# A change to a kernel

A Trainium2 kernel in Tile for eight cores. Each change is traced through the code before it is run; then its result is given, and at the end why.

## The inputs

From the reference program:

~~~python
kernel_name = 'mk_sandwich_d1_jaxref_r8_72153a'
~~~

The reference program's inputs, by name, type and shape, before any split over the cores:

~~~text
L0_attn_x: bfloat16 [2, 2048, 128]
L0_attn_wq: bfloat16 [128, 1024]
L0_attn_wk_down: bfloat16 [128, 64]
L0_attn_wv_down: bfloat16 [128, 64]
L0_attn_wk_up: bfloat16 [32, 128]
L0_attn_wv_up: bfloat16 [32, 128]
L0_attn_wo: bfloat16 [1024, 128]
L0_ffn_w1_w: bfloat16 [512, 128]
L0_ffn_w1_s: bfloat16 [512]
L0_ffn_w2_w: bfloat16 [512, 128]
L0_ffn_w2_s: bfloat16 [512]
L0_ffn_h1_w: bfloat16 [512, 512]
L0_ffn_h1_s: bfloat16 [512]
L0_ffn_h2_w: bfloat16 [512, 512]
L0_ffn_h2_s: bfloat16 [512]
L0_ffn_w3_w: bfloat16 [128, 512]
L0_ffn_w3_s: bfloat16 [128]
~~~

## The kernel

This version passes the check below. Parts that the changes do not touch are left out, as marked.

~~~python
import numpy as np
import concourse.bass as bass
import concourse.tile as tile
from concourse import mybir
from concourse.libnrt import PhysicalAddress, get_dma_mask_from_physical, logical_to_physical_core_id
ACT = mybir.ActivationFunctionType
ALU = mybir.AluOpType
F32 = mybir.dt.float32
BF16 = mybir.dt.bfloat16
EPS = 1e-5
SCALE = 128.0 ** -0.5
MASKED = -1e30
DEN_MIN, DEN_MAX = 1e-20, 1e20
def _mask(src, dst):
    return 0xFFFF if src == dst else get_dma_mask_from_physical(src, dst)
def _phys(arm, r):
    return logical_to_physical_core_id(arm.logical - arm.logical % 8 + r, arm.node_id_4)
def root_of(arm):
    dst = _phys(arm, 0)
    return PhysicalAddress.from_phys(dst, node_id=arm.node_id_4), _mask(_phys(arm, arm.logical % 8), dst)
def total_inc(arm):
# ... lines 22 to 27 stand in the diff
    out = outs[0]
    x = ins["L0_attn_x"]
    import contextlib
    ENG = [mybir.EngineType.PE, mybir.EngineType.Activation, mybir.EngineType.DVE, mybir.EngineType.Pool, mybir.EngineType.SP]
    st = contextlib.ExitStack()
    with st:
        cp = st.enter_context(tc.sbuf_pool(name="const", bufs=1))
        wk = st.enter_context(tc.sbuf_pool(name="work", bufs=2))
        pp = st.enter_context(tc.sbuf_pool(name="probs", bufs=6))
        ps_stack = contextlib.ExitStack()
        ps_v = st.enter_context(tc.psum_pool(name="ps_v", bufs=1))
        ps_m = st.enter_context(tc.psum_pool(name="ps_m", bufs=3))
        ps_s = ps_stack.enter_context(tc.psum_pool(name="ps_s", bufs=2))
# ... lines 41 to 43 left out
            return ps_m.tile(shape, dt, name="misc", tag="misc")
# ... lines 45 to 58 left out
        wn, sc = {}, {}
        for n in ("w1", "w2", "h1", "h2"):
            sc[n] = const([128, 4], BF16, f"{n}s")
            nc.sync.dma_start(out=sc[n][:], in_=ins[f"L0_ffn_{n}_s"].rearrange("(p t) -> p t", t=4))
# ... lines 63 to 68 left out
        for n in ("w1", "w2", "h1", "h2"):
# ... lines 70 to 74 left out
        order = tc.manual_schedule(engines={mybir.EngineType.PE, mybir.EngineType.Activation,
                                            mybir.EngineType.DVE, mybir.EngineType.Pool})
        order.__enter__()
        heat_ps = ps_v.tile([128, 512], F32, name="pv")
        def heat(k, n=512):
            for _ in range(k):
                PE.matmul(heat_ps[:, 0:n].rearrange("p (a q) -> p a q", q=128), lhsT=ident[:],
                          rhs=ident[:, None, :].to_broadcast([128, n // 128, 128]), start=True, stop=True)
# ... lines 83 to 94 left out
        gat = const([128, 4, 8, 128], BF16, "gat")
        res = const([128, 4, 128], BF16, "res")
        den_ok = const([128, 4, 8], BF16, "den_ok")
        ones = const([128, 1], BF16, "ones")
        n_ok = const([1, 1], mybir.dt.int32, "n_ok")
        V.memset(ident[:], 1.0)
        V.memset(epst[:], EPS)
        S.activation(warm[:, 0:1], epst[:], ACT.Sqrt)
        G.affine_select(out=ident[:], in_=ident[:], compare_op=ALU.is_equal, fill=0.0,
# ... lines 104 to 106 left out
        G.memset(ones[:], 1.0)
# ... lines 108 to 110 left out
        cidx = V.snap(V.partition_id() % 4, min_val=0, max_val=3)
        def late_consts():
            G.memset(wqk[:].bitcast(F32), 0.0)
            for j in range(4):
                G.memset(VL[j][:, :, :, 32:33], 1.0)
            for cp_ in range(4):
                blk = mask4[32 * cp_:32 * cp_ + 32]
                G.affine_select(out=blk, in_=blk, compare_op=ALU.is_ge, fill=MASKED,
                                base=-cp_, pattern=[[1, 4], [0, 4], [4, 32]], channel_multiplier=-4)
        def late_memsets():
            for t in range(1, 4):
                G.memset(dg[1][t][:].bitcast(F32)[:, :, :, 0:16 * t], 0.0)
        def gat_memset(j):
            G.memset(gat[:, j].bitcast(F32), 0.0)
# ... lines 125 to 131 left out
        def wku_trans():
            t = misc([128, 512], BF16)
            PE.transpose(t[:, 0:32], wku[:], ident[0:32, 0:32])
            S.copy(wkuT[:], t[:, 0:32])
        wqk_ps = []
        def wqk_mm(g):
            if g == 0:
                wqk_ps.append(misc([128, 2, 4, 32], F32))
# ... lines 140 to 146 left out
        wT = {n: const([128, 4, 128], BF16, f"{n}T") for n in ("w1", "w2", "w3")}
        for n in ("h1", "h2"):
            wT[n] = const([128, 4, 4, 128], BF16, f"{n}T")
        dg3 = const([128, 128], BF16, "dg_w3")
        cen = const([128, 128], BF16, "cen_w3")
        w2sh = const([128, 4], BF16, "w2sh")
        def scale_w(n, ts=range(4)):
            if n == "w3":
                G.tensor_tensor(dg3[:], ident[:], s3[:].to_broadcast([128, 128]), op=ALU.mult)
                G.memset(cen[:], -1.0 / 128)
                G.tensor_tensor(cen[:], cen[:], s3[:].to_broadcast([128, 128]), op=ALU.mult)
                return
            if n == "w2" and 0 in ts:
                G.tensor_scalar(w2sh[:], sc[n][:], 0.5, None, op0=ALU.mult)
            sv = w2sh if n == "w2" else sc[n]
            for t in ts:
                G.tensor_tensor(wn[n][:, t, :], wn[n][:, t, :], sv[:, t:t + 1].to_broadcast([128, wn[n].shape[2]]),
                                op=ALU.mult)
        st0 = [const([128, 4, 6], F32, f"stt{j}") for j in range(4)]
        mv0 = [const([128, 4, 2], F32, f"mv0{j}") for j in range(4)]
        r0 = [const([128, 4], F32, f"r0{j}") for j in range(4)]
        xns = [const([128, 4, 128], BF16, f"xn{j}") for j in range(4)]
        xqTs = [const([128, 128], BF16, f"xqT{j}") for j in range(4)]
        xnTs = [const([128, 4, 4, 32], BF16, f"xnT{j}") for j in range(4)]
        def bn(j, cs):
# ... lines 172 to 176 left out
        def sqrt_rstd(j):
            S.activation(r0[j][:], mv0[j][:, :, 1], ACT.Sqrt, bias=epst[:, 0:1])
        def norm(j):
            for c in range(4):
                V.tensor_scalar(xns[j][:, c, :], x_sb[j][:, c, :], mv0[j][:, c, 0:1], r0[j][:, c:c + 1],
                                op0=ALU.subtract, op1=ALU.mult)
# ... lines 183 to 195 left out
        def qproj(j, split=False):
            qp = misc([128, 4, 128], F32)
            qb = misc([128, 4, 128], F32) if split else qp
# ... lines 199 to 202 left out
        def put_qt(j, qp, qb):
            if qp is not qb:
                S.copy(QT[j][:, 2:4], qb[:, 2:4])
# ... lines 206 to 216 left out
        def pool_rstd(j):
            e = wk.tile([128, 4], F32, name="e_ln0")
            V.tensor_scalar(e[:], mv0[j][:, :, 1], EPS, None, op0=ALU.add)
            G.tensor_tensor(r0[j][:], e[:], nhalf[:], op=ALU.pow)
# ... lines 221 to 223 left out
        hA = [hA01[:, :, 0], hA01[:, :, 1]] + [const([128, 4, 128], BF16, f"hA{j}")[:] for j in (2, 3)]
        hG = {}
        tail_pool = []
        def big():
            return tail_pool[0].tile([128, 4, 128], F32, name="big")
        def shifted_layer(fb):
# ... lines 230 to 251 left out
            def rstd(var, nm):
                r = new([128, 1], F32, nm)
                S.activation(r[:], var, ACT.Sqrt, bias=epst[:, 0:1])
# ... lines 255 to 265 left out
            with tc.For_i(0, 4) as j:
# ... lines 267 to 284 left out
                V.tensor_scalar(hi[:], mx[:], -1.0, None, op0=ALU.mult)
# ... lines 286 to 294 left out
                pvt = ps_v.tile([128, 512], F32, name="pv")
                pv = pvt[:, 0:264].rearrange("p (h e) -> p h e", h=8)
                for k in range(4):
                    for t in range(4):
                        P = pp.tile([128, 2, 4, 128], BF16, name="P")
# ... lines 300 to 309 left out
                rc, on = new([128, 8], F32, "rcf"), new([128, 8, 32], BF16, "onf")
# ... lines 311 to 321 left out
                x2, xf = new([128, 128], F32, "x2f"), new([128, 128], BF16, "xff")
                V.scalar_tensor_tensor(x2[:], ap_[:], r[:, 0:1], Xj[:], op0=ALU.mult, op1=ALU.add)
                mv, r = moments(x2[:], "b")
                V.tensor_scalar(xf[:], x2[:], mv[:, 0:1], r[:, 0:1], op0=ALU.subtract, op1=ALU.mult)
# ... lines 326 to 329 left out
                pa, pb = big(), big()
                for t in range(4):
                    PE.matmul(pa[:, t], lhsT=wT["w1"][:, t], rhs=xT[:], start=True, stop=True)
                    PE.matmul(pb[:, t], lhsT=wT["w2"][:, t], rhs=xT[:], start=True, stop=True)
                th, h = new([128, 4, 128], F32, "thf"), new([128, 4, 128], BF16, "hf")
                S.activation(th[:], pa[:], ACT.Tanh, scale=0.5)
                V.scalar_tensor_tensor(th[:], th[:], 1.0, pa[:], op0=ALU.add, op1=ALU.mult)
                V.tensor_tensor(h[:], th[:], pb[:], op=ALU.mult)
                for n in ("h1", "h2"):
                    ph = misc([128, 4, 128], F32)
                    mm4(ph, wT[n], h)
                    S.activation(h[:], ph[:], ACT.Gelu)
                pf = misc([128, 128], F32)
                for ti in range(4):
                    PE.matmul(pf[:], lhsT=h[:, ti], rhs=wT["w3"][:, ti], start=(ti == 0), stop=(ti == 3))
                r = moments(pf[:], "c")[1]
                V.scalar_tensor_tensor(res[:, bass.ds(j, 1)].rearrange("p o d -> p (o d)"), pf[:], r[:, 0:1], x2[:],
                                       op0=ALU.mult, op1=ALU.add)
# ... lines 348 to 353 left out
        N = len(steps)
        sps, Ps, pvs, ons = {}, {}, {}, {}
        def emit_s(n):
            j, jk, t, diag, first, last = steps[n]
            q0 = 32 * t if diag else 0
            w = 4 * (128 - q0)
            sps[n] = ps_s.tile([128, 2, 512], F32, name="sps")
            if diag:
                for g in range(2):
                    PE.matmul(sps[n][:, g, 0:w].rearrange("k (r q) -> k r q", r=4)[:, :, 0:32], lhsT=ident[:],
                              rhs=mask[:], start=True, stop=False, skip_group_check=True)
            for g in range(2):
                PE.matmul(sps[n][:, g, 0:w], lhsT=KT[jk][64 * g:64 * g + 64, t * 128:(t + 1) * 128],
                          rhs=QT[j][64 * g:64 * g + 64, :, q0:128], start=not diag, stop=True,
                          skip_group_check=diag)
        def emit_exp(n):
            j, jk, t, diag, first, last = steps[n]
            q0 = 32 * t if diag else 0
            w = 4 * (128 - q0)
            P = dg[j % 2][t] if diag else pp.tile([128, 2, 4, 128], BF16, name="P")
            Ps[n] = P
            S.activation(P[:, :, :, q0:128], sps[n][:, :, 0:w].rearrange("k g (r q) -> k g r q", r=4),
                         ACT.Exp, scale=SCALE)
        def emit_pv(n):
            j, jk, t, diag, first, last = steps[n]
            if first:
                pvs[j] = ps_v.tile([128, 512], F32, name="pv")
            pvt = pvs[j]
            pv = pvt[:, 0:264].rearrange("p (h e) -> p h e", h=8)
            for h in range(8):
                g, r = h // 4, h % 4
                PE.matmul(pv[:, h, :], lhsT=Ps[n][:, g, r, :], rhs=VL[jk][:, t, g, :],
                          start=(first and h == 0), stop=last, skip_group_check=True)
        def emit_dummy(j, k):
            PE.matmul(pvs[j][:, 264:512].rearrange("p (a q) -> p a q", a=2)[:, 0:k], lhsT=ident[:],
                      rhs=ident[:, None, 0:124].to_broadcast([128, k, 124]), start=False, stop=True, skip_group_check=True)
        def emit_on(j):
            pv = pvs[j][:, 0:264].rearrange("p (h e) -> p h e", h=8)
            rc = wk.tile([128, 8], F32, name="rc")
            V.reciprocal(rc[:], pv[:, :, 32])
            on = const([128, 8, 32], BF16, f"on{j}")
            V.tensor_tensor(on[:], pv[:, :, 0:32], rc[:, :, None].to_broadcast([128, 8, 32]), op=ALU.mult)
            ons[j] = on
        def emit_ok(j):
            pv = pvs[j][:, 0:264].rearrange("p (h e) -> p h e", h=8)
            big_enough = wk.tile([128, 8], BF16, name="big_enough")
            V.tensor_scalar(big_enough[:], pv[:, :, 32], DEN_MIN, None, op0=ALU.is_ge)
            V.scalar_tensor_tensor(den_ok[:, j], pv[:, :, 32], DEN_MAX, big_enough[:], op0=ALU.is_le, op1=ALU.mult)
# ... lines 402 to 407 left out
        heat(6)
# ... lines 409 to 418 left out
        S.activation(r1[:], mv1[:, 1:2], ACT.Sqrt, bias=epst[:, 0:1])
        S.copy(wqT[:, 0:4, :], t0[:])
        S.activation(warm[:, 1:2], epst[:], ACT.Exp)
# ... lines 422 to 424 left out
        heat(1, 256)
        wqk_mm(0)
        tp = trans(0)
        V.tensor_scalar(xq1[:], own(1), mv1[:, 0:1], r1[:, 0:1], op0=ALU.subtract, op1=ALU.mult)
        V.tensor_copy(xqTs[0][:], tp[:, bass.ds(cidx, 1), :].rearrange("p o q -> p (o q)"))
        wqk_mm(1)
        heat(2)
        V.tensor_copy(xnTs[0][:], tp[:].rearrange("d c (t p) -> d t c p", t=4))
        qq = qproj(0, True)
        kp = kproj(0)
        heat(1)
        put_qt(0, *qq)
        S.copy(KT[0][:, 0:128], kp[:, 0:128])
        V.tensor_copy(KT[0][:, 128:512], kp[:, 128:512])
        t1o = misc([128, 128], BF16)
        PE.transpose(t1o[:], xq1[:], ident[:])
# ... lines 441 to 507 stand in the diff
                env[key] = f(*a)
            return go
        def ln0_ops(j, nm, src, after, prio, fin_dur, fin, give=None):
            v, r = const([128, 1], F32, f"v{nm}{j}"), const([128, 1], F32, f"r{nm}{j}")
            sq = const([128, 129], BF16, f"sq{nm}{j}")
            k = f"{nm}{j}"
            op("sq" + k, "A", 250, lambda: S.activation(sq[:], src(), ACT.Square, scale=128 ** -0.5, accum_out=v[:]), after, prio)
            op("pw" + k, "G", 505, lambda: G.tensor_tensor(r[:], v[:], nhalf[:, 0:1], op=ALU.pow), ["sq" + k], prio)
            env["r", k] = r
            return op("fin" + k, "D", fin_dur, lambda: fin(v, r), ["pw" + k], prio, give=give)
        def eps_col(key):
            env[key] = misc([128, 512], F32)
            V.memset(env[key][:, 128:129], (128 * EPS) ** 0.5)
        def ln_ops(j, nm, src, after, prio, fin_dur, fin, give=None):
# ... lines 522 to 524 left out
            op("bn" + k, "D", 202, lambda: V.bn_stats(s6[:], src()), after, prio)
            op("ag" + k, "D", 75, lambda: V.bn_aggr(mv[:], s6[:]), ["bn" + k], prio)
            op("ep" + k, "D", 70, lambda: V.tensor_scalar(e[:], mv[:, 1:2], EPS, None, op0=ALU.add), ["ag" + k], prio)
            op("pw" + k, "G", 505, lambda: G.tensor_tensor(r[:], e[:], nhalf[:, 0:1], op=ALU.pow), ["ep" + k], prio)
            return op("fin" + k, "D", fin_dur, lambda: fin(mv, r), ["pw" + k], prio, give=give)
        def chunk_ops(j, dq, dk, own=False):
            if True:
                for c in range(4):
                    op(f"bn{j}{c}", "D", 202, lambda c=c: bn(j, [c]), prio=dq - 5)
                op(f"ag{j}", "D", 300, lambda: aggr(j), [f"bn{j}{c}" for c in range(4)], dq - 4)
                op(f"e0{j}", "D", 71, lambda: V.tensor_scalar(r0[j][:], mv0[j][:, :, 1], EPS, None, op0=ALU.add),
                   [f"ag{j}"], dq - 4)
                op(f"pw{j}", "G", 983, lambda: G.tensor_tensor(r0[j][:], r0[j][:], nhalf[:], op=ALU.pow), [f"e0{j}"], dq - 4)
            for c in range(4):
                op(f"nm{j}{c}", "D", 223,
                   lambda c=c: V.tensor_scalar(xns[j][:, c, :], x_sb[j][:, c, :], mv0[j][:, c, 0:1], r0[j][:, c:c + 1],
                                               op0=ALU.subtract, op1=ALU.mult), [f"pw{j}"], dq - 3)
            op(f"tr{j}", "P", 270, keep(f"tr{j}", trans, j), [f"nm{j}{c}" for c in range(4)], dq - 2, take=["misc"])
            if not own:
                op(f"xq{j}", "D", 131, lambda: V.tensor_copy(
                    xqTs[j][:], env[f"tr{j}"][:, bass.ds(cidx, 1), :].rearrange("p o q -> p (o q)")), [f"tr{j}"], dq - 2)
                op(f"q{j}", "P", 264, keep(f"q{j}", lambda: qproj(j)[0]), [f"xq{j}"], dq - 1, take=["misc"])
                op(f"Q{j}", "D", 600, lambda: V.tensor_copy(QT[j][:], env[f"q{j}"][:]), [f"q{j}"], dq - 1, give=["misc"])
            op(f"xn{j}", "D", 331, lambda: V.tensor_copy(
                xnTs[j][:], env[f"tr{j}"][:].rearrange("d c (t p) -> d t c p", t=4)),
               [f"tr{j}"] + ([] if own else [f"xq{j}"]), dk - 3, give=["misc"])
            op(f"k{j}", "P", 264, keep(f"k{j}", kproj, j), [f"xn{j}"], dk - 1, take=["misc"])
            op(f"K{j}", "D", 600, lambda: V.tensor_copy(KT[j][:], env[f"k{j}"][:]), [f"k{j}"], dk - 1, give=["misc"])
            op(f"v{j}", "P", 140, keep(f"v{j}", vproj, j), [f"xn{j}"], dk, take=["misc"])
            op(f"V{j}", "D", 331, lambda: put_vl(j, env[f"v{j}"]), [f"v{j}"], dk, give=["misc"])
        op("q1", "P", 264, keep("q1", lambda: qproj(1)[0]), prio=.2, take=["misc"])
        op("Q1", "D", 600, lambda: V.tensor_copy(QT[1][:], env["q1"][:]), ["q1"], .2, give=["misc"])
        op("v0", "P", 140, keep("v0", vproj, 0), prio=.5, take=["misc"])
        op("V0", "D", 331, lambda: put_vl(0, env["v0"]), ["v0"], 1.5, give=["misc"])
# ... lines 559 to 561 left out
        def wvo_t():
            env["wvot"] = misc([128, 512], BF16)
            PE.transpose(env["wvot"][:, 0:32], wvu[:], ident[0:32, 0:32])
        def wvo_mm():
            t = env["wvom"] = misc([128, 2, 128], F32)
# ... lines 567 to 570 left out
        op("wvot", "P", 70, wvo_t, prio=8, take=["misc"], ready=10500)
        op("wvoT", "D", 85, lambda: V.tensor_copy(wvuT[:], env["wvot"][:, 0:32]), ["wvot"], 8, give=["misc"])
        op("wvom", "P", 270, wvo_mm, ["wvoT"], 9, take=["misc"], ready=12200)
        op("wvor", "D", 331, lambda: V.tensor_reduce(wvo_m[:], env["wvom"][:], axis=mybir.AxisListType.X, op=ALU.add),
           ["wvom"], 10)
        op("wvos", "D", 70, lambda: V.tensor_scalar(wvo_m[:], wvo_m[:], -1.0 / 128, None, op0=ALU.mult), ["wvor"], 10)
        for g in range(2):
            op(f"wvo{g}", "D", 258, lambda g=g: V.tensor_scalar(wvo[:, g, :], env["wvom"][:, g, :], wvo_m[:, g:g + 1], None,
                                                               op0=ALU.add), ["wvos"] + (["wvo0"] if g else []), 10,
               give=["misc"] if g else None)
        def scale_ops(n, prio, dur, ready):
            names = []
            for t in range(4):
                names.append(op(f"sc{n}{t}", "G", dur, lambda t=t: scale_w(n, [t]), prio=prio, ready=ready))
            return names
        def tr_w(n, ti=None):
            def go():
                t = env[n, ti] = misc([128, 4, 128], BF16)
                for to in range(4):
                    s = wn[n][:, to, :]
                    if ti is not None:
                        s = s.rearrange("o (p t) -> o t p", t=4)[:, ti, :]
                    PE.transpose(t[:, to, :], s, ident[:])
            return go
        for n, prio, ready in (("w1", 8, 12600), ("w2", 11, 13000)):
            sc_ = scale_ops(n, prio, 355 + (46 if n == "w2" else 0), ready)
            op(n + "t", "P", 270, tr_w(n), sc_, prio + 8, take=["misc"])
            op(n, "D", 331, lambda n=n: V.tensor_copy(wT[n][:], env[n, None][:]), [n + "t"], prio + 8, give=["misc"])
        for n, prio, ready in (("h1", 14, 14500), ("h2", 20, 16100)):
            late = 34 if n == "h1" else 37
            sc_ = scale_ops(n, prio, 995, ready)
            for ti in range(4):
                op(f"{n}t{ti}", "P", 270, tr_w(n, ti), sc_, late + ti, take=["misc"])
                op(f"{n}{ti}", "D", 331, lambda n=n, ti=ti: V.tensor_copy(wT[n][:, ti], env[n, ti][:]), [f"{n}t{ti}"],
                   late + ti, give=["misc"])
        H = {n: [f"{n}{ti}" for ti in range(4)] for n in ("h1", "h2")}
        def w3_mm():
            t = env["w3t"] = misc([128, 4, 128], F32)
# ... lines 609 to 612 left out
        op("sc3", "G", 850, lambda: scale_w("w3"), prio=22, ready=16500)
        op("w3t", "P", 530, w3_mm, ["sc3"], 40, take=["misc"])
        op("w3", "D", 600, lambda: V.tensor_copy(wT["w3"][:], env["w3t"][:]), ["w3t"], 40, give=["misc"])
        for j in range(4):
            op(f"gat{j}", "G", 455, lambda j=j: gat_memset(j), prio=26 + j)
        def post_ops(j, p):
# ... lines 619 to 633 left out
            op(f"tpo{j}", "P", 135, tpo, [f"on{j}"], p(0), take=["misc"])
            op(f"onT{j}", "D", 200, lambda: V.tensor_copy(onT[:], env["tpo", j][:]), [f"tpo{j}"], p(1), give=["misc"])
            if j == 3:
                op("z", "D", 65, lambda: eps_col(("ap", 3)), ["on3"], p(2), take=["misc"])
            op(f"ap{j}", "P", 135, ap, [f"onT{j}", "wvo1"] + (["z"] if j == 3 else []), p(2), take=None if j == 3 else ["misc"])
            if j < 3:
                ln_ops(j, "l1", lambda: env["ap", j][:], [f"ap{j}"], p(3), 263, lambda mv, r: V.scalar_tensor_tensor(
                    x2s[j][:], env["ap", j][:], r[:, 0:1], x_sb[j][:, bass.ds(cidx, 1), :].rearrange("p o d -> p (o d)"),
                    op0=ALU.mult, op1=ALU.add), give=["misc"])
                ln_ops(j, "l2", lambda: x2s[j][:], [f"finl1{j}"], p(5), 256, lambda mv, r: V.tensor_scalar(
                    xf[:], x2s[j][:], mv[:, 0:1], r[:, 0:1], op0=ALU.subtract, op1=ALU.mult))
            else:
                mvx, xc, vxe = const([128, 2], F32, "mvx"), const([128, 128], F32, "xc"), const([128, 1], F32, "vxe")
                x2c, cj = const([128, 128], F32, "x2c"), const([128, 128], BF16, "cj")
                c2, va, vb, r2 = [const([128, 1], F32, n) for n in ("c2", "va", "vb", "r2")]
                op("mvx", "D", 70, lambda: V.tensor_copy(
                    mvx[:], mv0[j][:, bass.ds(cidx, 1), :].rearrange("p o s -> p (o s)")), [f"ag{j}"], 38)
                op("xc", "D", 256, lambda: V.tensor_scalar(xc[:], own(j), mvx[:, 0:1], None, op0=ALU.subtract), ["mvx"], 38)
                op("vxe", "D", 70, lambda: V.tensor_scalar(vxe[:], mvx[:, 1:2], 1.0 + EPS, None, op0=ALU.add), ["mvx"], 38)
# ... lines 653 to 663 stand in the diff
                   ["vab", "finl13"], p(3))
                op("x2", "D", 256, lambda: V.tensor_scalar(x2s[j][:], x2c[:], mvx[:, 0:1], None, op0=ALU.add),
                   ["finl13"], p(3) + 3)
            op(f"trx{j}", "P", 68, trx, [f"finl2{j}"], p(7), take=["misc"])
            op(f"xfT{j}", "D", 131, lambda: V.tensor_copy(xfT[j][:], env["trx", j][:]), [f"trx{j}"], p(8), give=["misc"])
        def up_mm(n, j, dst):
            for t in range(4):
                PE.matmul(dst[:, t, :], lhsT=wT[n][:, t, :], rhs=xfT[j][:], start=True, stop=True)
        def ffn_ops(j, p):
# ... lines 673 to 675 left out
                    env[n, "up", j] = misc([128, 4, 128], F32)
                    up_mm(n, j, env[n, "up", j])
                return go
            op(f"pa{j}", "P", 270, mm("w1"), [f"xfT{j}", "w1"], p(9), take=["misc"])
            op(f"pb{j}", "P", 270, mm("w2"), [f"xfT{j}", "w2", f"pa{j}"], p(11), take=["misc"])
            op(f"th{j}", "A", 480, lambda: S.activation(th[:], env["w1", "up", j][:], ACT.Tanh, scale=0.5), [f"pa{j}"], p(10))
            op(f"u{j}", "D", 602, lambda: V.scalar_tensor_tensor(u[:], th[:], 1.0, env["w1", "up", j][:], op0=ALU.add,
# ... lines 683 to 689 stand in the diff
            j, jk, t, diag, first, last = steps[n]
            w = 128 - 32 * t if diag else 128
            need = [f"Q{j}"] + ([f"K{jk}"] if jk else [])
            need = [a for a in need if a != "Q0"]
            if n > 1:
                op(f"S{n}", "P", 50 + int(1.67 * w) + (180 if diag else 0), lambda n=n: emit_s(n), [f"~S{n - 1}"] + need, n - 1,
                   take=["sps"])
# ... lines 697 to 712 stand in the diff
        ffn_ops(1, lambda i: 15 + 1.2 * i)
        post_ops(2, lambda i: 26 + i)
        ffn_ops(2, lambda i: 26 + i)
        post_ops(3, lambda i: 38.5)
        op("table", "A", 1400, lambda: S.activation(warm[:, 0:1], epst[:], ACT.Gelu), [f"exp{N - 1}", "th0", "th1", "th2"], 41)
        def safe_mm():
            env["safe"] = misc([128, 512], F32)
            PE.matmul(env["safe"][0:1, 0:32], lhsT=ones[:], rhs=den_ok[:].rearrange("p j h -> p (j h)"), start=True, stop=True)
        n_okf = const([1, 1], F32, "n_okf")
        op("sf0", "P", 130, safe_mm, [f"ok{j}" for j in range(4)], 39.5, take=["misc"])
        op("sf1", "D", 98, lambda: V.tensor_reduce(n_okf[:], env["safe"][0:1, 0:32], axis=mybir.AxisListType.X, op=ALU.add),
           ["sf0"], 39.5, give=["misc"])
        op("sf2", "D", 69, lambda: V.tensor_copy(n_ok[:], n_okf[:]), ["sf1"], 39.5)
        gp = {n: const([128, 4, 2, 128], BF16, f"pair{n}") for n in ("h1", "h2")}
        go_ = {n: const([128, 4, 128], BF16, f"one{n}") for n in ("h1", "h2")}
        for n in ("h1", "h2"):
            hG[n, 0], hG[n, 1], hG[n, 2] = gp[n][:, :, 0], gp[n][:, :, 1], go_[n][:]
        def hid_ops(n, nm, w, src, after, prio, kind):
            def piece(to, tis):
                def go():
                    if 0 in tis and (to == 0 or w == 2 and to == 2):
                        env[nm] = (big()[:].rearrange("p (t s) q -> p t s q", t=2) if kind == "big" else
                                   misc([128, 4, 128], F32)[:] if kind == "misc" else
                                   ps_v.tile([128, 512], F32, name="pv")[:].rearrange("p (t q) -> p t q", t=4))
                        env[nm, to // 2] = env[nm]
                    for ti in tis:
                        PE.matmul(env[nm][:, to % 2 if w == 2 else to], lhsT=wT[n][:, ti, to, :], rhs=src[:, ti],
                                  start=(ti == 0), stop=(ti == 3))
                return go
            last = None
            for to in range(4):
                for tis in ([[0], [1], [2], [3]] if w == 2 else [[0, 1], [2, 3]]):
                    new = last is None or w == 2 and to == 2 and tis[0] == 0
                    last = op(f"{nm}{to}{tis[0]}", "P", 132, piece(to, tis), after + H[n] if last is None else [last], prio,
                              take=[kind] if new else None)
                if w == 2 and to % 2:
                    op(f"{nm}g{to}", "A", 480, lambda to=to: S.activation(gp[n][:, to - 1:to + 1], env[nm, to // 2], ACT.Gelu),
                       [last, "table"], prio, give=[kind])
            if w == 1:
                op(f"{nm}g3", "A", 480, lambda: S.activation(go_[n][:], env[nm], ACT.Gelu), [last, "table"], prio, give=[kind])
# ... lines 753 to 759 stand in the diff
                for ti in range(4):
                    PE.matmul(pf, lhsT=hG["h2", j][:, ti], rhs=wT["w3"][:, ti], start=(ti == 0), stop=(ti == 3))
            op(f"z{j}", "D", 65, lambda: eps_col(("pf", j)), after[:1], prio + 1, take=["misc"])
# ... lines 763 to 770 stand in the diff
                env[n, 3, i] = big() if kind == "big" else misc([128, 4, 128], F32)
                for t in range(2):
                    PE.matmul(env[n, 3, i][:, t, :], lhsT=wT[n][:, 2 * i + t, :], rhs=xfT[3][:], start=True, stop=True)
            return go
        for i in range(2):
            op(f"pa3{i}", "P", 132, up3("w1", i, "misc"), ["xfT3"], 38.5 + i / 100, take=["misc"])
        for i in range(2):
            op(f"pb3{i}", "P", 132, up3("w2", i, "big"), ["pa31"], 38.6 + i / 100, take=["big"])
        for i in range(2):
            hs = slice(2 * i, 2 * i + 2)
            op(f"th3{i}", "A", 264, lambda i=i: S.activation(th3[i][:], env["w1", 3, i][:, 0:2], ACT.Tanh, scale=0.5),
               [f"pa3{i}", "table"], 38.5 + i / 10)
            op(f"u3{i}", "D", 335, lambda i=i: V.scalar_tensor_tensor(u3[i][:], th3[i][:], 1.0, env["w1", 3, i][:, 0:2],
                                                                      op0=ALU.add, op1=ALU.mult),
               [f"th3{i}"], 38.5 + i / 10, give=["misc"])
# ... lines 786 to 804 stand in the diff
            def mm(a, tis, tos):
                def go():
                    if a == 0:
                        env[k, 0], env[k, 1] = big(), big()
                    for to, ti in [(to, ti) for to in tos for ti in tis] if a else [(to, ti) for ti in tis for to in tos]:
                        PE.matmul(env[k, to // 2][:, to % 2], lhsT=wT[n][:, ti, to, :], rhs=src[:, ti],
                                  start=(ti == 0 and to % 2 == 0), stop=(ti == 3), skip_group_check=True)
                return go
            op(k + "0", "P", 528, mm(0, [0, 1], range(4)), after[:1], 50, take=["big", "big"])
            op(k + "1", "P", 264, mm(1, [2, 3], [0, 1]), [k + "0"] + after, 50)
            op(k + "2", "P", 264, mm(2, [2, 3], [2, 3]), [k + "1"], 50)
            for i in range(2):
# ... lines 817 to 829 stand in the diff
                shifted_layer(fb)
            send(range(4))
        order.__exit__(None, None, None)
        for arm in tc.SwitchCoreId([mybir.EngineType.Pool]):
# ... lines 834 to 841 stand in the diff
~~~

## The check

Each version is built for the chip and then run in the instruction-level simulator with its race detector on. The run must end, and the outputs must be finite and agree with the reference within bounds. A version can fail by a data race, a semaphore race, a deadlock, NaN or inf, wrong values, a read of memory that it has not written, or a refusal by the build. The simulator fills memory that was never written with NaN and refuses most reads of bytes that still belong to an earlier tile. Tile gives a tile its slot at its first write; tiles of one tag take their slots in the order in which the code first writes them, while other ready work may be reordered; a deadlock over slots is found when the kernel is built. The race detector takes semaphore waits and drains, with what follows from them, as order. Queue order serves between TensorE's matmuls and transposes, except in the row-tile case below; on another engine it does not order a compute instruction's write after an earlier compute instruction's read, whatever the distance. It also counts as data races, when nothing orders them, two engines on one PSUM bank and 32-partition quadrant, reads included; two matmuls from different row tiles of one tiling mode into one bank and quadrant; and two Pool instructions in which different Q7 cores both read or both write the same 16 partitions, the cores being counted from each operand's start partition. A wait on an engine's compute instruction covers its earlier compute instructions. Most reads of SBUF or PSUM bytes last written under another tensor's name are refused, padding included.

## Change 1, to the kernel above

~~~diff
--- before.py
+++ after.py
@@ -22,6 +22,27 @@
     return sum(_mask(_phys(arm, r), _phys(arm, 0)).bit_count() for r in range(8))
 def input_shard_spec():
     return {"L0_attn_x": ("core_a", None, None)}
+ORDER = """
+gat3 gat2 gat1 gat0 exp0 bn12 bn13 q1 bn10 v0 bn11 exp1 Q1 +1 +1 S2 ag1 exp2 +2 +1 +1 S3 e01 bn22 pw1 bn23 exp3 +2 +1
+wvot bn20 S4 wvoT V0 S5 exp4 bn21 pv0 nm13 pv1 nm10 pv2 nm12 pv3 exp5 nm11 wvom on0 tr1 scw10 S6 xn1 scw22 S7 ok0 exp6
+scw12 k1 ag2 v1 scw23 e02 pv4 K1 pv5 pw2 exp7 pv6 V1 +1 +1 S8 wvor scw11 S9 nm20 exp8 nm23 scw13 wvos pv7 nm21 scw21 w1t
+nm22 wvo0 tpo0 sch22 exp9 S10 w1 onT0 tr2 wvo1 exp10 sch23 pv8 bn30 ap0 xq2 pv9 xn2 q2 pv10 bnl10 k2 scw20 Q2 S11 sch21
+agl10 K2 S12 exp11 w2t exp12 epl10 bn32 pwl10 pv11 bn33 v2 finl10 S13 sch11 S14 exp13 on1 ok1 sch13 tpo1 exp14 onT1 S15
+V2 pv12 pv13 bnl20 sch12 exp15 ap1 agl20 S16 epl20 bn31 ag3 pv14 pwl20 exp16 mvx pv15 e03 finl20 pw3 S17 w2 exp17 +1
+trx0 S18 vxe xfT0 xc sc3 nm31 pv16 pa0 exp18 nm33 nm30 pv17 S19 nm32 sch10 exp19 bnl11 tr3 agl11 pv18 epl11 xq3 S20
+pwl11 xn3 exp20 sch20 +1 +1 S21 finl11 q3 exp21 bnl21 v3 pv19 agl21 V3 pv20 S22 epl21 th0 Q3 pwl21 S23 exp22 pv21 u0
+exp23 S24 finl21 pb0 pv22 exp24 trx1 hA0 pv23 S25 xfT1 on2 h2t2 exp25 S26 h22 tpo2 k3 onT2 exp26 pa1 K3 pb1 S27 th1 ok2
+S28 exp27 u1 ap2 pv24 pv25 bnl12 pv26 exp28 agl12 S29 epl12 hA1 h2t1 pwl12 pv27 exp29 h21 pv28 S30 finl12 bnl22 +1 S31
+exp30 agl22 epl22 pv29 h1t3 pwl22 exp31 S32 finl22 pv30 h13 trx2 exp32 S33 xfT2 +1 S34 exp33 pv31 pa2 pv32 exp34 S35 th2
+S36 exp35 u2 pv33 h2t3 pv34 h1t2 h23 exp36 pv35 S37 h12 h1t0 exp37 pv36 S38 h10 pb2 exp38 S39 hA2 h1t1 exp39 pv37 pv38
+h11 h2t0 oneA00 oneA02 h20 oneA10 table pv39 oneA12 oneA20 on3 oneA22 oneA30 oneA32 pairA00 pairA01 z tpo3 ok3 pairA02
+pairA03 oneAg3 onT3 pairA10 pairA11 ap3 pairA12 pairA13 sql13 pairA20 pairA21 pairAg1 pwl13 pairA22 cov pairA23 pairA30
+pairA31 pairA32 va sf0 vb pairA33 w3t sf1 sf2 pairAg3 vab finl13 finl23 pairB00 pairB01 x2 pairB02 trx3 pairB03 xfT3
+pairB10 pairB11 w3 pairB12 pa31 pb30 pa30 th31 pb31 pairB13 th30 pairB20 u31 pairB21 pairBg1 pairB22 pairB23 u30 pairB30
+pairB31 hA31 pairB32 pairB33 hA30 pairBg3 | oneB00 oneB02 oneB10 z1 oneB12 z0 out1 out0 sql31 lasth10 sql30 pwl31 oneB20
+lasth11 pwl30 finl31 lasth12 lasth1g0 oneB22 oneB30 finl30 lasth1g1 oneB32 lasth20 send01 oneBg3 lasth21 lasth22 z2
+lasth2g0 out2 lasth2g1 z3 sql32 out3 pwl32 sql33 finl32 pwl33 finl33
+"""
 def kernel(tc, ins, outs):
     nc = tc.nc
     V, S, G, PE = nc.vector, nc.scalar, nc.gpsimd, nc.tensor
@@ -441,67 +462,24 @@
         emit_s(0)
         V.tensor_copy(xqTs[1][:], t1o[:])
         emit_s(1)
-        LAT = {"PA": 200, "PD": 200, "AP": 175, "AD": 155, "DP": 165, "DA": 160, "DG": 155, "GD": 70, "GP": 120,
-               "AG": 70, "DD": 127, "AA": 130, "GG": 100, "PP": 0}
-        free = {"P": 8450, "A": 8020, "D": 8220, "G": 5000}
-        bufs = {"misc": [8350, 7300, 8250], "sps": [], "pv": [0], "big": []}
-        waiting, done, uid = [], {}, [0]
-        def op(name, eng, dur, fn, after=(), prio=0, take=None, give=None, ready=0, lat=None):
-            uid[0] += 1
-            waiting.append(dict(name=name, eng=eng, dur=dur, fn=fn, after=after, prio=prio, take=take, give=give,
-                                ready=ready, id=uid[0]))
+        ops, phase, live = {}, [0], [None]
+        def op(name, eng, dur, fn, after=(), prio=0, take=None, give=None, ready=0, live=None):
+            ops[name] = dict(name=name, eng=eng, dur=dur, fn=fn, after=list(after), prio=prio, take=take or [],
+                             give=give or [], ready=ready, live=live, phase=phase[0])
             return name
-        def start_of(o):
-            t = max(free[o["eng"]], o["ready"])
-            if o["eng"] == "P" and (o["name"][0] == "S") != rows[0]:
-                t = max(t, drained[0])
-            for a in o["after"]:
-                e, end = done.get(a.strip("~"), (None, 0))
-                if e is None:
-                    return None
-                t = max(t, end + (0 if a[0] == "~" else LAT.get(e + o["eng"], 150)))
-            for k in set(o["take"] or ()):
-                need = o["take"].count(k)
-                if len(bufs[k]) < need:
-                    return None
-                t = max(t, sorted(bufs[k])[need - 1])
-            return t
-        live, rows, drained = [None], [False], [0]
-        def schedule(until=None):
-            while waiting and (until is None or until not in done):
-                cand = {}
-                for o in waiting:
-                    t = start_of(o)
-                    if t is not None:
-                        cand.setdefault(o["eng"], []).append((t, o["prio"], o["id"], o))
-                assert cand, [(o["name"], o["after"], o["take"]) for o in waiting]
-                eng = min(cand, key=lambda e: min(c[0] for c in cand[e]))
-                tol = {"P": 90, "A": 60, "D": 60, "G": 250}[eng]
-                for t, p, _, o in sorted(cand[eng], key=lambda c: c[:3]):
-                    if not any(p2 < p and t + o["dur"] > max(t2, t) + tol for t2, p2, _, o2 in cand[eng]):
-                        break
-                if eng == "P" and t - free["P"] > 170 and live[0] != "none":
-                    k = 2 if t - free["P"] > 280 else 1
+        emitted = set()
+        def emit(tokens):
+            for tok in tokens:
+                if tok[0] == "+":
                     if live[0] is None:
-                        heat(1, 128 * k)
+                        heat(1, 128 * int(tok[1:]))
                     else:
-                        emit_dummy(live[0], k)
-                    free["P"] += 55 * k
+                        emit_dummy(live[0], int(tok[1:]))
                     continue
-                waiting.remove(o)
+                o = ops[tok]
+                assert all(a.strip("~") in emitted or a.strip("~") in ("S0", "S1") for a in o["after"]), tok
+                emitted.add(tok)
                 o["fn"]()
-                end = t + o["dur"]
-                free[eng] = end
-                if eng == "P":
-                    rows[0], drained[0] = o["name"][0] == "S", end + 109
-                done[o["name"]] = (eng, end)
-                for k in (o["take"] or ()):
-                    bufs[k].remove(min(bufs[k]))
-                for g in (o["give"] or ()):
-                    bufs[g].append(end + 170)
-                trace(o, t)
-        def trace(o, t):
-            pass
         env = {}
         def keep(key, f, *a):
             def go():
@@ -653,11 +631,11 @@
                 ln0_ops(j, "l1", lambda: env["ap", j][:, 0:129], [f"ap{j}", "table"], p(3), 263, lambda v, r: V.scalar_tensor_tensor(
                     x2c[:], env["ap", j][:, 0:128], r[:, 0:1], xc[:], op0=ALU.mult, op1=ALU.add), give=["misc"])
                 op("cov", "D", 263, lambda: V.scalar_tensor_tensor(cj[:], env["ap", j][:, 0:128], 2.0 / 128, xc[:], op0=ALU.mult,
-                                                                   op1=ALU.mult, accum_out=c2[:]), [f"ap{j}", "xc"], p(3))
+                                                                   op1=ALU.mult, accum_out=c2[:]), ["sql13", "xc"], p(3))
                 r = env["r", "l13"]
-                op("va", "D", 72, lambda: V.tensor_scalar(va[:], r[:], -EPS, c2[:, 0:1], op0=ALU.mult, op1=ALU.add),
+                op("va", "D", 130, lambda: V.tensor_scalar(va[:], r[:], -EPS, c2[:, 0:1], op0=ALU.mult, op1=ALU.add),
                    ["pwl13", "cov"], p(3) - .2)
-                op("vb", "D", 72, lambda: V.tensor_scalar(vb[:], va[:], r[:, 0:1], vxe[:, 0:1], op0=ALU.mult, op1=ALU.add),
+                op("vb", "D", 190, lambda: V.tensor_scalar(vb[:], va[:], r[:, 0:1], vxe[:, 0:1], op0=ALU.mult, op1=ALU.add),
                    ["va", "vxe"], p(3) - .2)
                 op("vab", "G", 505, lambda: G.tensor_tensor(r2[:], vb[:], nhalf[:, 0:1], op=ALU.pow), ["vb"], p(3))
                 op("finl23", "D", 256, lambda: V.tensor_scalar(xf[:], x2c[:], r2[:, 0:1], None, op0=ALU.mult),
@@ -683,7 +661,6 @@
                                                                  op1=ALU.mult), [f"th{j}"], p(11), give=["misc"])
             op(f"hA{j}", "D", 602, lambda: V.tensor_tensor(hA[j], u[:], env["w2", "up", j][:], op=ALU.mult),
                [f"u{j}", f"pb{j}"], p(12), give=["misc"])
-        done["S0"], done["S1"] = ("P", 7750), ("P", 8500)
         ends = [n for n in range(N) if steps[n][5]]
         offs = [n for n in range(N) if not steps[n][3]]
         for n in range(N):
@@ -697,16 +674,15 @@
             after = [f"S{n}"] + ([f"~exp{n - 1}"] if n else [])
             if not diag and offs.index(n) >= 6:
                 after.append(f"pv{offs[offs.index(n) - 6]}")
-            op(f"exp{n}", "A", 52 + int(6.66 * w), lambda n=n: emit_exp(n), after, n, give=["sps"])
-            after = [f"exp{n}", f"V{jk}"] + ([f"pv{n - 1}"] if n else []) + ([f"ok{j - 1}"] if first and j else [])
+            op(f"exp{n}", "A", 52 + int(6.66 * w), lambda n=n: emit_exp(n), after, n, give=["sps"] if n < N - 1 else ["big"] * 4)
+            after = [f"exp{n}", f"V{jk}"] + ([f"pv{n - 1}"] if n else [])
             def pv(n=n, j=j, last=last):
                 emit_pv(n)
-                live[0] = "none" if last else j
-            op(f"pv{n}", "P", 195, pv, after, n + 2.5)
+                live[0] = j
+            op(f"pv{n}", "P", 195, pv, after, n + 2.5, live="none" if last else j, take=["pv"] if first else None)
             if last:
                 op(f"on{j}", "D", 590, lambda j=j: emit_on(j), [f"pv{n}"], n + 1 if j < 3 else 38)
-                op(f"ok{j}", "D", 280, lambda j=j: emit_ok(j), [f"on{j}"], n + 1 if j < 3 else 39, give=["pv"] if j == 3 else None)
-        bufs["pv"] = []
+                op(f"ok{j}", "D", 280, lambda j=j: emit_ok(j), [f"on{j}"], n + 1 if j < 3 else 39, give=["pv"])
         post_ops(0, lambda i: 8 + 1.2 * i)
         ffn_ops(0, lambda i: 8 + 1.2 * i)
         post_ops(1, lambda i: 15 + 1.2 * i)
@@ -753,7 +729,6 @@
         hid_ops("h1", "oneA", 1, hA[2], ["hA2"], 42, "misc")
         hid_ops("h1", "pairA", 2, hA01, ["hA0", "hA1"], 43, "big")
         hid_ops("h2", "pairB", 2, gp["h1"], ["pairAg1", "pairAg3"], 44, "big")
-        hid_ops("h2", "oneB", 1, go_["h1"], ["oneAg3"], 46, "pv")
         def out_ops(j, after, prio):
             def mm():
                 pf = env["pf", j][:, 0:128]
@@ -763,8 +738,6 @@
             op(f"out{j}", "P", 264, mm, after + ["w3", f"z{j}"], prio)
             return ln0_ops(j, "l3", lambda: env["pf", j][:, 0:129], [f"out{j}"], prio + .1, 263, lambda mv, r: V.scalar_tensor_tensor(
                 res[:, j, :], env["pf", j][:, 0:128], r[:, 0:1], x2s[j][:], op0=ALU.mult, op1=ALU.add), give=["misc"])
-        out_ops(0, ["pairBg1", "pairBg3"], 45)
-        out_ops(1, ["pairBg1", "pairBg3"], 47)
         th3, u3 = [[const([128, 2, 128], F32, f"{n}3{i}") for i in range(2)] for n in ("th", "u")]
         def up3(n, i, kind):
             def go():
@@ -786,19 +759,6 @@
             op(f"hA3{i}", "D", 335, lambda i=i, hs=hs: V.tensor_tensor(hA[3][:, hs], u3[i][:], env["w2", 3, i][:, 0:2],
                                                                      op=ALU.mult),
                [f"u3{i}", f"pb3{i}"], 38.65 + i / 10, give=["big"])
-        schedule(f"exp{N - 1}")
-        ps_stack.close()
-        tail_pool.append(st.enter_context(tc.psum_pool(name="ps_t", bufs=4)))
-        bufs["big"] = [done[f"exp{N - 1}"][1] + 170] * 4
-        cc = st.enter_context(tc.collective(replica_groups=[list(range(8))], shared_outs=[gat[:]], sems=4))
-        schedule()
-        safe = nc.values_load(n_ok[0:1, 0:1], min_val=0, max_val=4096, engines=ENG)
-        def send(js):
-            for arm in tc.SwitchCoreId([mybir.EngineType.Pool]):
-                root, emask = root_of(arm)
-                for j in js:
-                    cc.remote_dma(gat[:, j, arm.logical % 8, :], res[:, j, :], remote_sem=cc.sems[j],
-                                  pid=root.pnc, routing_id=root.rid, dma_engine_mask=emask)
         def hid3_ops(n, src, after):
             g = const([128, 4, 128], BF16, f"last{n}")
             k = "last" + n
@@ -817,13 +777,32 @@
                 op(f"{k}g{i}", "A", 264, lambda i=i: S.activation(g[:, 2 * i:2 * i + 2], env[k, i][:, 0:2], ACT.Gelu),
                    [f"{k}{i + 1}"], 50, give=["big"])
             return g[:], [f"{k}g0", f"{k}g1"]
+        phase[0] = 1
+        g, a = hid3_ops("h1", hA[3], ["hA30", "hA31"])
+        hG["h2", 3], a = hid3_ops("h2", g, a)
+        hid_ops("h2", "oneB", 1, go_["h1"], ["oneAg3"], 46, "pv")
+        out_ops(0, ["pairBg1", "pairBg3"], 45)
+        out_ops(1, ["pairBg1", "pairBg3"], 47)
+        out_ops(2, ["oneBg3"], 51)
+        out_ops(3, a, 50)
+        op("send01", "G", 800, lambda: send([0, 1]), ["finl30", "finl31"], 49)
+        before, inside = [part.split() for part in ORDER.split("|")]
+        def send(js):
+            for arm in tc.SwitchCoreId([mybir.EngineType.Pool]):
+                root, emask = root_of(arm)
+                for j in js:
+                    cc.remote_dma(gat[:, j, arm.logical % 8, :], res[:, j, :], remote_sem=cc.sems[j],
+                                  pid=root.pnc, routing_id=root.rid, dma_engine_mask=emask)
+        assert sorted(t for t in before + inside if t[0] != "+") == sorted(ops)
+        cut = before.index(f"exp{N - 1}") + 1
+        emit(before[:cut])
+        ps_stack.close()
+        tail_pool.append(st.enter_context(tc.psum_pool(name="ps_t", bufs=4)))
+        cc = st.enter_context(tc.collective(replica_groups=[list(range(8))], shared_outs=[gat[:]], sems=4))
+        emit(before[cut:])
+        safe = nc.values_load(n_ok[0:1, 0:1], min_val=0, max_val=4096, engines=ENG)
         with tc.If(safe >= 4096, preferred_fallthrough_block=True) as fast:
-            g, a = hid3_ops("h1", hA[3], ["hA30", "hA31"])
-            hG["h2", 3], a = hid3_ops("h2", g, a)
-            out_ops(2, ["oneBg3"], 51)
-            out_ops(3, a, 50)
-            send([0, 1])
-            schedule()
+            emit(inside)
             send([2, 3])
         with fast.Else():
             with tc.sbuf_pool(name="shifted", bufs=1) as fb:
@@ -834,8 +813,8 @@
             if arm.logical % 8 == 0:
                 for j in range(4):
                     cc.wait_inc(cc.sems[j], total_inc(arm), acquire=[gat[:, j]])
-        if True:
-            for j in range(4):
+        for j in range(4):
+            if True:
                 nc.sync.dma_start(
                     out=out.rearrange("b (j i c) d -> j i b (c d)", j=4, i=128)[j],
                     in_=gat[:, j].rearrange("i (b c) d -> i b (c d)", b=2))
~~~

### Trace

1. The hunks in order.
 - (a) A string `ORDER` of op names and `+k` tokens is added, split by `|`.
 - (b) The list scheduler (`start_of`, `schedule`, `LAT`, `bufs`) goes; `op` now only records, and `emit` runs tokens in `ORDER`'s sequence. This touches all slots of tags misc, sps, pv and big, and the PE fillers (`heat`, `emit_dummy`).
 - (c) `cov` now follows `sql13`; some durations change.
 - (d) `done["S0"]`, `done["S1"]` go.
 - (e) `exp`/`pv`/`ok` bookkeeping: `pv` takes "pv", `ok{j}` gives it, and `live[0] = j` is always set.
 - (f) `oneB`, `out0` and `out1` move after `phase[0] = 1`; `hid3_ops` and all `out_ops` are recorded before emission; `send01` becomes an op; the `If` body is `emit(inside)`.
 - (g) The last loop swaps `for` and `if True`.

2. Filler tokens. Does a `+k` write a pv tile already handed on? The steps are n 0-3 for j=0, 4-11 for j=1, 12-23 for j=2 and 24-39 for j=3. Before `pv0`, `live[0]` is None, so `+1` and `+2` call `heat` on `heat_ps`. Later ones: `pv6 V1 +1 +1 S8` (j=1), `exp17 +1` (after `pv15`, j=2), `exp20 sch20 +1 +1` (j=2), `bnl22 +1 S31` and `xfT2 +1 S34` (j=3). None stands between a last `pv` and the next first one. This closes on the token positions.

3. The pv slot (`bufs=1`). `pv4`, `pv12` and `pv24` write the next tile, and the old one is read by `on{j}` and `ok{j}`. The order has `ok0` before `pv4`, `ok1` before `pv12` and `ok2` before `pv24`. `oneB00` stands in the second part, after `ok3`. No cycle.

4. sps (2 slots). S(n) needs exp(n-2) earlier. First: `exp0` precedes `S2`. Middle: `exp21 ... S22 ... S23 exp22`, where S23 needs exp21. Also `exp32 S33 ... S34 exp33` and `exp34 S35 th2 S36`. Last: `exp37` precedes `S39`. Holds.

5. misc (3 slots), counted by take and give. `q1` 1, `v0` 2, `Q1` 1, `wvot` 2, `wvoT` 1, `V0` 0, `wvom` 1, `tr1` 2, `xn1` 1, `k1` 2, `v1` 3, `K1` 2, `V1` 1, `w1t` 2, `tpo0` 3, `w1` 2, `onT0` 1, `tr2` 2, `wvo1` 1, `ap0` 2, `xn2` 1, `q2` 2, `k2` 3, `Q2` 2, `K2` 1, `w2t` 2, `v2` 3, `finl10` 2, `tpo1` 3. In the middle, `pa0` 2, `tr3` 3, `xn3` 2. Near the end, `h2t0` 1, `oneA00` 2, `h20` 1, `z` 2, `tpo3` 3, `oneAg3` 2, `onT3` 1, `sf0` 2, `w3t` 3, `sf1` 2, `finl13` 1, `trx3` 2, `xfT3` 1, `w3` 0, `pa31` 1, `pa30` 2, then `u31`, `u30` leave 0. Never above 3, and zero at the branch.

6. big (4 slots). `pairA00` and `pairA20` are both back by `pairAg3`. `pairB00`, `pb30`, `pb31` and `pairB20` make exactly 4, then `pairBg1`, `hA31`, `hA30` and `pairBg3` return them. `lasth10` takes two inside the branch. Fits.

7. Explicit dependencies. `emit` asserts each `after` name was emitted. Samples hold: `ag2` follows `bn20`-`bn23`, `pb30` follows `pa31`, `z2` follows `oneBg3`, `z3` follows `lasth2g0`. The assert covers only what `after` lists, so it raises a question: which ops depended on the old scheduler's tie-break by `id` instead of on an `after`?

8. The weight-scale ops are such a group: `names.append(op(f"sc{n}{t}", "G", dur, lambda t=t: scale_w(n, [t]), prio=prio, ready=ready))` gives no `after` among t = 0..3. For "w2" the body is not symmetric in t:
 - `if n == "w2" and 0 in ts:` then `G.tensor_scalar(w2sh[:], sc[n][:], 0.5, None, op0=ALU.mult)` writes `w2sh` only for t = 0;
 - `sv = w2sh if n == "w2" else sc[n]` and `sv[:, t:t + 1].to_broadcast(...)` reads it for every t.
 The removed scheduler sorted by time, priority and `id`, so equal entries came out as t = 0 first.

9. The new sequence for w2: `scw10 S6 xn1 scw22`, later `scw12 k1 ag2 v1 scw23`, later `scw21`, and only after `k2` comes `scw20`. So the traced order is t = 2, 3, 1, 0. At `scw22`, `G.tensor_tensor(wn["w2"][:, 2, :], ..., w2sh[:, 2:3]...)` reads column 2 of `w2sh`. Who wrote it? `w2sh = const([128, 4], BF16, "w2sh")` is only a `tile()` call, and the sole printed write is inside `scw20`, three ops later on the same engine. A dependency tracker sees no earlier write to wait for; the later write becomes a write after these reads. The tile has not had its first write, so it has no slot with data, and its bytes are never written at that point.

10. Could an unprinted line fill `w2sh`? The printed guard `0 in ts` performs the write, and nothing printed calls `scale_w("w2", ...)` earlier; a second scaling of `wn["w2"]` would be wrong in any case. The other scale groups do not share this: w1, h1 and h2 read `sc[n]`, loaded by `nc.sync.dma_start(out=sc[n][:], ...)`, so `sch22` before `sch20` is harmless.

11. The rest, briefly. `res` rows 0 and 1 are now written inside the fast branch, but `shifted_layer` writes every `res` row over `For_i(0, 4)`, so both arms fill it. `send01` follows `finl30` and `finl31`. `cc` and `send` are bound before any token calls them. `cov` and `sql13` both read ap3's PSUM bank from two engines; the Trainium skill's PSUM page names read-read pairs as collisions, and Tile orders same-bank pairs. Hunk (g) changes nothing.

12. Weighing. Slots, banks and the branch hold up. The certain fault, on every schedule, is `scw22` reading `w2sh` before `scw20` creates its content. It is met early, before any output. If it were let through, NaN would reach `wT["w2"]` and the outputs, but the unwritten read comes first. Forecast: the change fails with a read of never-written memory at the w2 scaling.

Verdict before the run: it reads memory that it has not written, or goes out of bounds (chance of passing: 4 in 100).

### Result

The version read memory that it had not written, or went out of bounds.

~~~text
concourse.bass_interp.WorkerFailure: Worker process crashed during simulation: 1 (exit code 1), 2 (exit code 1), 3 (exit code 1), 4 (exit code 1), 5 (exit code 1), 6 (exit code 1), 7 (exit code 1), 8 (exit code 1)
Worker 1 raised RuntimeError: Attempt to read data for sbuf tensor w2sh_212 (id: 70) accessed memory that's uninitialized
(The other workers' errors are in this exception's `raised`, and on stderr.)
~~~

## Trying a fix

Steps 8 and 9 found this fault. The message from worker 1 names `w2sh_212`, id 70, which is `w2sh`; all eight workers crash. The added `ORDER` must put `scw20` first, and an `after` must record that need so that the assert in `emit` sees it.

~~~diff
--- before.py
+++ after.py
@@ -25,7 +25,7 @@
 ORDER = """
 gat3 gat2 gat1 gat0 exp0 bn12 bn13 q1 bn10 v0 bn11 exp1 Q1 +1 +1 S2 ag1 exp2 +2 +1 +1 S3 e01 bn22 pw1 bn23 exp3 +2 +1
-wvot bn20 S4 wvoT V0 S5 exp4 bn21 pv0 nm13 pv1 nm10 pv2 nm12 pv3 exp5 nm11 wvom on0 tr1 scw10 S6 xn1 scw22 S7 ok0 exp6
+wvot bn20 S4 wvoT V0 S5 exp4 bn21 pv0 nm13 pv1 nm10 pv2 nm12 pv3 exp5 nm11 wvom on0 tr1 scw10 S6 xn1 scw20 S7 ok0 exp6
 scw12 k1 ag2 v1 scw23 e02 pv4 K1 pv5 pw2 exp7 pv6 V1 +1 +1 S8 wvor scw11 S9 nm20 exp8 nm23 scw13 wvos pv7 nm21 scw21 w1t
-nm22 wvo0 tpo0 sch22 exp9 S10 w1 onT0 tr2 wvo1 exp10 sch23 pv8 bn30 ap0 xq2 pv9 xn2 q2 pv10 bnl10 k2 scw20 Q2 S11 sch21
+nm22 wvo0 tpo0 sch22 exp9 S10 w1 onT0 tr2 wvo1 exp10 sch23 pv8 bn30 ap0 xq2 pv9 xn2 q2 pv10 bnl10 k2 scw22 Q2 S11 sch21
 agl10 K2 S12 exp11 w2t exp12 epl10 bn32 pwl10 pv11 bn33 v2 finl10 S13 sch11 S14 exp13 on1 ok1 sch13 tpo1 exp14 onT1 S15
 V2 pv12 pv13 bnl20 sch12 exp15 ap1 agl20 S16 epl20 bn31 ag3 pv14 pwl20 exp16 mvx pv15 e03 finl20 pw3 S17 w2 exp17 +1
@@ -560,5 +560,6 @@
             names = []
             for t in range(4):
-                names.append(op(f"sc{n}{t}", "G", dur, lambda t=t: scale_w(n, [t]), prio=prio, ready=ready))
+                names.append(op(f"sc{n}{t}", "G", dur, lambda t=t: scale_w(n, [t]), prio=prio, ready=ready,
+                                after=["scw20"] if n == "w2" and t else []))
             return names
         def tr_w(n, ti=None):
~~~

With the two tokens exchanged, `scw20` writes all four columns of `w2sh` before `scw23`, `scw21` and `scw22` read them, and all four still precede `w2t`. No token is added or lost, so the sorted comparison holds, and no PSUM count moves. The remaining risk is a later fault that the early stop hid, such as one in `send01` inside the branch or in the moved output ops. The printed orders there hold, so a pass is likely. Chance of passing: 82 in 100.

The patched version passed the check.

The run confirms that writing `w2sh` before its readers cures the fault, and that nothing hidden behind it fails the check; the patched version was not run on a chip. In `ORDER` only the places of `scw20` and `scw22` are exchanged. The added `after` feeds only `emit`'s assert and was not tested alone. "`ORDER` must put `scw20` first" is too strong: the write could have been an op of its own, placed before all four.

## Why change 1 failed

The code decides the case: an op may be listed in any order that its `after` allows, and `scale_ops` recorded none, so the assert in `emit` had nothing to object to when `ORDER` put three readers of `w2sh` before `scw20`, its only writer. Before the change, equal candidates were sorted by time, priority and `id`, which put t = 0 first; that was the only protection. A chip would be harmed too (not run): three of the four `wn["w2"]` slices would be multiplied by whatever bytes lay there.

The trace in hindsight. Steps 8 and 9 decided it. Step 9 is false in one count: `scw20` "three ops later on the same engine". Between `scw22` and `scw20` the Pool tokens are `scw12`, `scw23`, `pw2`, `scw11`, `scw13`, `scw21`, `sch22` and `sch23`, so `scw20` is the ninth Pool op after it. The failing run settles step 10's doubt: no left-out line fills `w2sh` before that read. Step 11's reading that Tile orders the `cov` and `sql13` reads was not reached by that run; the patched version keeps both ops in the same order and passed, which agrees with it.

To carry over. When a computed schedule is replaced by a hand-listed order, look for needs that only a former tie-break met, for instance a shared tile that the body writes at t = 0 only. Check that the list places each writer before its readers, and record the need as a dependency where an assert can then catch a slip.
